# A change to a kernel

A Trainium2 kernel in raw Bass. Each change is traced through the code before it is run; then its result is given, and at the end why.

## The inputs

From the reference program:

~~~python
kernel_name = 'mk_perceiver_d2_seqx_r4_c86b9d'
~~~

The reference program's inputs, by name, type and shape:

~~~text
x: float32 [32, 64, 256]
ctx_768: float32 [32, 256, 192]
mask_BxS2_bk0: bool [32, 256]
L0_xattn_W_q: float32 [256, 512]
L0_xattn_W_k: float32 [192, 512]
L0_xattn_W_v: float32 [192, 512]
L0_xattn_W_o: float32 [512, 256]
L0_xattn_b_o: float32 [256]
L0_attn_wq: float32 [256, 256]
L0_attn_wk_a: float32 [64, 256]
L0_attn_wk_b: float32 [256, 64]
L0_attn_wv_a: float32 [64, 256]
L0_attn_wv_b: float32 [256, 64]
L0_attn_wo: float32 [256, 256]
L0_ffn_weight: float32 [256, 256]
L0_ffn_ln_gamma: float32 [256]
L0_ffn_ln_beta: float32 [256]
L1_xattn_Wq: float32 [256, 256]
L1_xattn_bq: float32 [256]
L1_xattn_Wk: float32 [256, 192]
L1_xattn_bk: float32 [256]
L1_xattn_Wv: float32 [256, 192]
L1_xattn_bv: float32 [256]
L1_xattn_Wo: float32 [256, 256]
L1_xattn_bo: float32 [256]
L1_attn_ln_scale: float32 [256]
L1_attn_ln_bias: float32 [256]
L1_attn_W_hidden: float32 [256, 1024]
L1_attn_b_hidden: float32 [1024]
L1_attn_W_qk: float32 [256, 128]
L1_attn_b_qk: float32 [128]
L1_attn_os_weight: float32 [2, 128]
L1_attn_os_bias: float32 [2, 128]
L1_attn_W_out: float32 [512, 256]
L1_attn_b_out: float32 [256]
L1_ffn_router_w: float32 [160, 256]
L1_ffn_expert_bias: float32 [160]
L1_ffn_w_gate: float32 [160, 128, 256]
L1_ffn_w_down: float32 [160, 256, 128]
L1_ffn_w_gate_shared: float32 [128, 256]
L1_ffn_w_down_shared: float32 [256, 128]
~~~

## The kernel

This version passes the check below. Parts that the changes do not touch are left out, as marked.

~~~python
from contextlib import ExitStack
from math import sqrt
import numpy as np
import concourse.bass as bass
from concourse import mybir
F32 = mybir.dt.float32
I32 = mybir.dt.int32
U32 = mybir.dt.uint32
U8 = mybir.dt.uint8
ALU = mybir.AluOpType
ACT = mybir.ActivationFunctionType
AX = mybir.AxisListType
P = 128
BATCHES, SEQ, DIM = 32, 64, 256
CTX, CDIM = 256, 192
TILES = BATCHES * SEQ // P
H0, D0 = 8, 64
H1, D1 = 16, 16
TOKENS = BATCHES * SEQ
EXPERTS, TOPK, INTER = 160, 8, 128
PAGE = 64
SLOTS = 32
DEEP = SLOTS // 8
PAIRS = TOKENS * TOPK
TURNS = -(-((PAIRS + EXPERTS * (PAGE - 1)) // PAGE) // SLOTS)
PAGES = SLOTS * TURNS
BLOCKS = PAGES // 2
DOUBLES = BLOCKS // 2
UNITS = DOUBLES // 2
AT_SP = 2
ROWS = PAGES * PAGE
CHUNKS = -(-PAGES // P)
PAGE_BITS = 9
NEAR = 4
WIDE = 272
NEG = -3.4028234663852886e38
PERIOD1, PERIOD2 = 26.0, 59.06
ORDER1 = {
    "keys": (-120.86, -12.67, -5.84, 0.77, 1.21),
    "rotate": (1.42, 1.43, 2.09, 2.31),
    "queries": (-28.31, -25.67, -24.35, -14.65, -13.55, -8.04, -6.94, -1.43),
    "keys_out": (0.55, 0.99, 4.74, 5.62),
    "attend": (8.92, 9.81),
    "unit0": (10.25, 10.69, 21.48, 23.47),
    "unit1": (11.79, 15.53, 18.84, 19.50),
    "unit2": (13.55, 16.64, 25.23, 27.87),
    "unit3": (13.77, 18.62, 22.14, 22.36),
    "gather": (21.92, 30.30, 35.58, 37.57, 38.67, 39.99, 40.43, 42.42),
    "latent": (43.30, 43.52, 46.38, 47.26, 47.70, 48.81, 49.91, 50.13, 50.35, 50.79, 51.67),
    "half0": (54.53, 55.42, 56.52, 57.18, 58.28, 58.94, 61.36),
    "clearing": (84.50, 107.19, 129.01, 149.72, 172.86, 196.87, 220.23, 242.04, 267.16, 289.64, 311.89, 332.60, 355.74, 379.31, 402.89, 424.70),
    "half1": (54.97, 57.84, 58.06, 58.72, 59.38, 60.48, 62.03),
    "project": (59.60, 59.82, 62.47, 62.91, 65.11, 66.21, 66.65, 67.09, 67.97, 69.08),
    "prepare": (68.19, 70.18, 70.40, 73.04, 75.03, 75.25),
    "keys_values": (357.94, 431.75, 436.82, 438.58, 441.45, 442.10, 442.11, 446.96, 461.28, 505.13),
    "contexts": (-117.99, 28.75, 30.08),
    "contexts_out": (29.86, 31.40, 34.26),
}
ORDER2 = {
    "keys_values": (-42.97, 143.67, 151.25, 161.85, 162.60, 166.38, 166.39, 173.20, 177.37, 180.02),
    "stage_c": (114.52, 117.55, 127.77, 129.67, 132.32, 132.70, 137.62, 139.13, 139.89, 142.92, 147.84),
    "scores0": (180.40,),
    "softmax2": (181.53, 186.46, 213.71, 216.36),
    "softmax1": (180.78, 184.94, 191.00, 197.81),
    "softmax0": (179.26, 184.56, 204.63, 209.93),
    "softmax3": (182.29, 193.65, 201.22, 208.41),
    "mix": (189.48, 212.96, 220.53, 223.94, 227.72, 229.61, 231.51, 231.89, 238.70),
    "softmax4": (196.30, 199.71, 218.26, 219.01),
    "scores1": (192.51,),
    "softmax5": (197.43, 205.38, 207.28, 212.20),
    "softmax7": (200.84, 209.55, 214.85, 224.69),
    "softmax6": (205.76, 217.12, 222.04, 228.10),
    "stage_e": (236.81, 253.84, 259.14, 262.55, 270.12, 271.64, 274.29, 275.80, 276.56, 276.94, 278.45, 278.83, 279.21, 281.86, 282.62, 283.37, 284.13, 286.40, 287.92, 288.30, 290.19, 292.84, 293.97, 295.11, 303.44),
    "stage_f": (300.79, 301.55, 302.30, 304.20, 305.71, 307.23, 311.01, 316.69, 320.48, 322.37, 332.59, 339.41, 343.95, 346.60, 352.28, 376.51, 377.64, 388.62, 391.27, 410.58),
    "count_pages": (333.73,),
    "common_in": (963.70, 1108.32, 1171.92, 1185.18, 1357.43, 1441.86, 1506.98, 1604.65),
    "order_pages": (1289.67, 1305.95, 1428.23, 1450.95, 1555.44, 1588.75),
    "common_turn": (1123.84, 1140.50, 1153.75, 1198.05, 1293.83, 1305.19, 1328.28, 1356.68),
    "common_up": (1135.58, 1151.48, 1276.42, 1326.01, 1338.13, 1352.13, 1481.23, 1489.18),
    "common_down": (1189.72, 1215.84, 1371.44, 1418.39, 1491.45, 1532.34, 1620.55, 1625.48),
    "common_out": (1199.18, 1316.55, 1327.15, 1449.43, 1463.44, 1477.83, 1636.08, 1782.97),
}
class Chain:
    def __init__(self, nc, ctx, eng, name):
        self.eng, self.sem, self.n = eng, ctx.enter_context(nc.semaphore(name)), 0
    def link(self, ins):
        self.n += 1
        ins.then_inc(self.sem, 1)
        self.eng.wait_ge(self.sem, self.n)
    def reset(self):
        if self.n:
            self.eng.sem_clear(self.sem)
        self.n = 0
def constants():
    ident = np.eye(P, dtype=np.float32)
    inv = 1.0 / 10000.0 ** (np.arange(0, D1, 2, dtype=np.float32) / D1)
    ang = np.arange(H1, dtype=np.float32)[:, None] * inv[None, :].astype(np.float32)
    rope = np.stack([np.cos(ang), np.sin(ang)]).astype(np.float32).reshape(1, 2 * P)
    return {
        "c_ident": ident, "c_head": (np.arange(P)[:, None] // D1 % 2 == np.arange(2)[None, :]).astype(np.float32), "c_rope": rope,
        "c_half": (np.arange(P)[:, None] // 64 == np.arange(2)[None, :]).astype(np.float32).repeat(D1, axis=1),
        "c_tri": np.triu(np.ones((P, P), np.float32), 1),
        "c_ones": np.ones((P, P), np.float32),
        "c_page": np.arange(CHUNKS * P, dtype=np.float32).reshape(CHUNKS, P).T,
        "c_pages": np.arange(PAGES, dtype=np.float32)[None, :],
        "c_owner": np.where(np.arange(EXPERTS) < EXPERTS - 1, 1.0, 1.0 - EXPERTS).astype(np.float32)[None, :],
        "c_pairs": ((np.arange(TILES)[None, :, None] * P + np.arange(P)[:, None, None]) * TOPK
                    + np.arange(TOPK)[None, None, :]).astype(np.uint32).reshape(P, TILES * TOPK),
    }
def bc(ap, axis, n):
    shape = list(ap.shape)
    shape[axis] = n
    return ap.broadcast_to(shape)
def phase2_weights(a, sb):
    loads = []
    def const(dst, src):
        loads.append((dst, src))
    def weights(name, rows, cols, p=P):
        w = sb(name, [p, rows // p, cols])
        const(w[:, :, :], a[name].rearrange("(c p) n -> p c n", p=p))
        return w
    def spread(name, n):
        w = sb(name, [P, n])
        const(w[:, :], bc(a[name].rearrange("(a n) -> a n", a=1), 0, P))
        return w
    def column(name, n):
        w = sb(name, [P, n])
        const(w[:, :], a[name])
        return w
    wf = weights("wf", DIM, DIM)
# ... lines 131 to 154 left out
    def __init__(self, nc, sem, name, plan):
        self.name, self.plan = name, plan
        self.sem = {e: sem(f"{name}_{e}") for e in ("pe", "dve", "act", "pool")}
        self.per, self.at = plan.get(name, ({e: 0 for e in self.sem}, {}))
        self.n, self.seen = {}, {}
    def done(self, i, e, ins, event):
        n = self.n.setdefault(i, {k: 0 for k in self.sem})
        n[e] += 1
        assert self.at.get(event, (e, n[e])) == (e, n[e]) and not any(v[e] for k, v in self.n.items() if k > i), (self.name, event, i)
        self.seen[event] = (e, n[e])
        self.plan[self.name] = (n, self.seen)
        ins.then_inc(self.sem[e], 1)
    def wait(self, eng, events, i):
        if i >= 0:
            e, k = max(self.at.get(event, ("pe", 1)) for event in ([events] if isinstance(events, str) else events))
            eng.wait_ge(self.sem[e], i * self.per[e] + k)
def weave(parts, order):
    due = []
    for start, name, part in parts:
        next(part)
        due.append([start + order[name][0], len(due), start, part, 0, order[name]])
    while due:
        due.sort()
        first = due[0]
        if next(first[3], due) is due:
            due.remove(first)
        else:
            first[4] += 1
            first[0] = max(first[0], first[2] + first[5][first[4]])
def later_keys(nc, a, G, D, bank, cT, kT, vv, weights, s_ctx):
    pe, act, sp = nc.tensor, nc.scalar, nc.sync
    wka, wkb, wva, wvb, bkd = weights
    def keys_values(i, banks_free=None):
# ... lines 188 to 225 left out
def phase2(nc, a, turns, keys_values, routes, rings, sem, bank, X, XN, ident, small, dchain, pool_waits, resident, kT, vv, qs, qb, bg2, sc):
    tops, rates, spots, table, xs_d, xf_d = routes
    ex, pT, xw, slot_id, w, xgT, (hidden, h), s_rows, s_table, s_w = rings
    pe, dve, act, pool, sp = nc.tensor, nc.vector, nc.scalar, nc.gpsimd, nc.sync
    ph = ExitStack()
    with ph:
        def sb(name, shape, dt=F32):
            return ph.enter_context(nc.sbuf_tensor(name, shape, dt))
        def pair(name, shape, dt=F32):
            return [sb(f"{name}{z}", shape, dt) for z in range(2)]
# ... lines 236 to 250 left out
        both = sb("bothC", [P, 512])
# ... lines 252 to 270 left out
        before = pair("before", [P, EXPERTS])
# ... lines 272 to 288 left out
        pool.memset(origin[:, :], 1.0).then_inc(s_set, 1)
        pool.memset(counts[:, :, :], 0.0).then_inc(s_set, 1)
        pool.memset(ends[1][:, :], 0.0).then_inc(s_set, 1)
        for z in range(2):
            pool.memset(xw[z][:, :, DIM:WIDE], 0.0).then_inc(s_set, 1)
        last_row = pool.to_reg(ROWS - 1)
        pe.transpose(bank[6][0:1, 0:P], sc[:, 7:8], ident[:, :]).then_inc(s_max, 1)
        dve.memset(ones_e[:, :], 1.0).then_inc(s_set, 1)
        dve.memset(lift[:, :], -1.0).then_inc(s_set, 1)
        dve.wait_ge(s_max, 1)
        dve.tensor_reduce(sc[0:1, 3:4], bank[6][0:1, 0:P], AX.X, ALU.max).then_inc(s_max, 1)
        pe.wait_ge(s_max, 2)
        pe.matmul(bank[7][:, 0:1], ones[0:1, 0, :], sc[0:1, 3:4], start=True, stop=True).then_inc(s_max, 1)
        dve.wait_ge(s_max, 3)
        link(dve.tensor_copy(sc[:, 2:3], bank[7][:, 0:1]))
        link(dve.reciprocal(sc[:, 3:4], sc[:, 2:3]))
        dve.tensor_scalar(sc[:, 5:6], sc[:, 2:3], float(np.float32(128.0 - 1e-5)) / 128, None, ALU.mult)
        link(dve.tensor_scalar(sc[:, 3:4], sc[:, 3:4], 128.0, None, ALU.mult))
        dve.tensor_scalar(sc[:, 4:5], sc[:, 2:3], sc[:, 1:2], 1.0 / 128, ALU.mult, ALU.mult)
        link(dve.tensor_scalar(sc[:, 6:7], sc[:, 5:6], -1.0, None, ALU.mult))
        dve.tensor_tensor(sc[:, 4:5], sc[:, 4:5], sc[:, 3:4], ALU.mult).then_inc(s_set, 1)
        for e in (pe, dve, pool):
            e.wait_ge(s_set, 11)
        dchain.reset()
        C, D, E, F, R, G = turns
        V, W, Y = (Count(nc, sem, n) for n in ("common_turn", "common_up", "common_down"))
        def halves(b):
            return b[:, 0:2 * P].rearrange("p (c n) -> p c n", c=2)
        def mean_var(S, i, st, x, name, scale=1.0, shift=1e-5):
            link(dve.bn_stats(st[:, 0:6], x))
            link(dve.bn_aggr(st[:, 6:8], st[:, 0:6]))
            S.done(i, "dve", dve.tensor_scalar(st[:, 8:9], st[:, 7:8], scale, shift, ALU.mult, ALU.add), name)
        def power(st):
            return pool.tensor_tensor(st[:, 9:10], st[:, 8:9], small[:, 0:1], ALU.pow)
        def stage_c(i):
            z = i % 2
            yield
            C.wait(pe, "qx", i - 1)
            D.wait(pe, "norm", i - 2)
            for c in range(2):
                last = pe.transpose(bank[4][:, c * P:(c + 1) * P], XN[:, i, c * P:(c + 1) * P], ident[:, :])
            C.done(i, "pe", last, "xqT")
            yield
            C.wait(dve, "xqT", i)
            C.wait(dve, "yc", i - 1)
            C.done(i, "dve", dve.tensor_scalar(xqT[:, :, :], halves(bank[4]), sc[:, 5:6], sc[:, 6:7], ALU.min, ALU.max), "xqTe")
            yield
            C.wait(pe, "xqTe", i)
            for c in range(2):
                last = pe.matmul(bank[4][:, DIM:512], xqT[:, c, :], tern[:, c, :], start=(c == 0), stop=(c == 1))
            C.done(i, "pe", last, "yc")
            yield
            C.wait(dve, "yc", i)
            C.wait(dve, "xb", i - 1)
            C.done(i, "dve", dve.scalar_tensor_tensor(out=x3[:, :], in0=bank[4][:, DIM:512], scalar=sc[:, 4:5], in1=X[:, i, :],
                                                      op0=ALU.mult, op1=ALU.add), "x3")
            C.wait(dve, "x3", i)
            mean_var(C, i, stC, x3[:, :], "var")
            yield
            C.wait(pool, "var", i)
            C.done(i, "pool", power(stC), "rstd")
            yield
            C.wait(dve, "rstd", i)
            C.wait(dve, "xnT", i - 1)
            C.done(i, "dve", dve.tensor_scalar(xnC[:, :], x3[:, :], stC[:, 6:7], stC[:, 9:10], ALU.subtract, ALU.mult), "xn")
            yield
            E.wait(pool, "x4", i - 2)
            C.wait(pool, "x3", i)
            C.done(i, "pool", pool.tensor_tensor(xbC[z][:, :], x3[:, :], bod[:, :], ALU.add), "xb")
            yield
            C.wait(pe, "xn", i)
            for c in range(2):
                last = pe.transpose(bank[4][:, c * P:(c + 1) * P], xnC[:, c * P:(c + 1) * P], ident[:, :])
            C.done(i, "pe", last, "xnT")
            yield
            C.wait(act, "xnT", i)
            C.wait(act, "q", i - 1)
            C.done(i, "act", act.copy(xT[:, :, :], halves(bank[4])), "xT")
            yield
            C.wait(pe, "xT", i)
            C.wait(pe, "x3", i)
            for m in range(2):
                for c in range(2):
                    last = pe.matmul(bank[4][:, DIM + m * P:DIM + (m + 1) * P], wqd[:, c, m * P:(m + 1) * P], xT[:, c, :],
                                     start=(c == 0), stop=(c == 1))
            C.done(i, "pe", last, "q")
            yield
            C.wait(act, "q", i)
            D.wait(act, "s1", i - 2)
            for m in range(2):
                src = bank[4][:, DIM + m * P:DIM + (m + 1) * P].rearrange("p (b t) -> p b t", b=2)
                for h in range(2):
                    last = act.activation(qx[z][:, m, :, h, :], src, ACT.Identity, bias=qb[:, m, h:h + 1], scale=qs[:, h:h + 1])
            C.done(i, "act", last, "qx")
        def scores(i, m):
            z = i % 2
            yield
            if m == 0:
                C.wait(pe, "qx", i)
                for name in ("k0e", "k1e", "v0e", "v1e"):
                    G.wait(pe, name, i)
            for b in range(2):
                for hp in range(4):
                    if m and b == 0:
                        D.wait(pe, f"e{hp}", i)
                    rows = slice(32 * hp, 32 * hp + 32)
                    last = pe.matmul(bank[hp][:, 256 * b:256 * b + 256], qx[z][rows, m, b, :, :].rearrange("p h t -> p (h t)"),
                                     kT[z][rows, m, 256 * b:256 * b + 256], start=True, stop=True)
            D.done(i, "pe", last, f"s{m}")
        def softmax(i, u):
            m, hp, bk = u // 4, u % 4, bank[4 + u % 2]
            yield
            D.wait(dve, f"s{m}", i)
            D.wait(dve, f"e{u}", i - 1)
            D.done(i, "dve", dve.tensor_reduce(nm[:, u, :], bank[hp][:, :].rearrange("p (b n) -> p b n", b=2), AX.X, ALU.max, negate=True), f"m{u}")
            yield
            D.wait(act, f"m{u}", i)
            D.wait(act, f"pT{u}", i - 1)
# ... lines 407 to 420 left out
            for q in range(4):
                last = pe.transpose(bk[:, q * P:(q + 1) * P], ex[:, u, q * P:(q + 1) * P], ident[:, :])
            D.done(i, "pe", last, f"pT{u}")
            yield
# ... lines 425 to 428 left out
        def mix(i):
# ... lines 430 to 446 left out
            for m in range(2):
                for b in range(2):
                    last = pe.transpose(bank[5][:, (2 * m + b) * P:(2 * m + b + 1) * P], recx[:, m, b, :], ident[:, :])
            D.done(i, "pe", last, "recT")
            yield
# ... lines 452 to 483 left out
        def stage_e(j):
# ... lines 485 to 511 left out
            for c in range(2):
                last = pe.transpose(bank[6][:, c * P:(c + 1) * P], xnE[:, 1, c * P:(c + 1) * P], ident[:, :])
            E.done(j, "pe", last, "xnT")
            yield
# ... lines 516 to 622 left out
        def grow(j):
            R.wait(pool, "spot", j)
            R.wait(pool, "ids", j - 1)
            pool.tensor_scalar(grown[:, 0, :], need[:, :], float(PAGE), None, ALU.mult)
            step(pool.tensor_tensor(grown[:, 1, :], more[:, :], fresh[:, 1, :], ALU.mult))
            pool.tensor_tensor(room[:, :], room[:, :], grown[:, 0, :], ALU.add)
            pool.tensor_tensor(lift[:, :], lift[:, :], grown[:, 0, :], ALU.add)
            R.done(j, "pool", pool.tensor_tensor(origin[:, :], origin[:, :], grown[:, 1, :], ALU.add), "grown")
        def stage_f(j):
# ... lines 632 to 635 left out
            for c in range(2):
                last = pe.transpose(bank[7][:, c * P:(c + 1) * P], xw[z][:, 0, c * P:(c + 1) * P], ident[:, :])
            F.done(j, "pe", last, "xfT")
            yield
# ... lines 640 to 709 left out
        def count_pages(j):
            yield
            few, many = P * TOPK * j // PAGE, (P * TOPK * (j + 1) + EXPERTS * (PAGE - 1)) // PAGE
            unsure = [c for c in range(CHUNKS) if P * (c + 1) > few and P * c < many]
            for n, c in enumerate(unsure):
                last = dve.scalar_tensor_tensor(out=(late[:, :], spot[:, 0, :])[n % 2], in0=ends[j % 2][:, 1:], scalar=page[:, c:c + 1],
                                                in1=owner[:, :] if j < TILES - 1 else ones_e[:, :], op0=ALU.is_le, op1=ALU.mult, accum_out=counts[:, c, j:j + 1])
                if n % 2 and c < unsure[-1]:
                    link(last)
            R.done(j, "dve", last, "counted")
            R.wait(dve, "counted", j)
        def order_pages():
# ... lines 722 to 734 left out
            for c in range(CHUNKS):
                last = pe.matmul(bank[7][:, c * P:(c + 1) * P], bc(keys[:, 0, c:c + 1], 1, P), ident[:, :], start=True, stop=True)
            last.then_inc(s_pages, 1)
            yield
# ... lines 739 to 769 left out
        def common_in():
            for n in range(TILES // 2):
                yield
                if n == 0:
                    D.wait(sp, [f"pT{u}" for u in range(8)], TILES - 1)
                V.wait(sp, "pe", n - 3)
                for z in range(2):
                    sp.wait_ge(s_xf[z], (n + 1) * 16)
                sp.dma_start(ex[:, 5 + n % 3, :].rearrange("p (g n) -> p g n", g=2), xf_d.rearrange("(q g p) n -> q p g n", g=2, p=P)[n]).then_inc(s_common[n % 3], 16)
        def common_turn():
            for n in range(TILES // 2):
# ... lines 781 to 785 left out
                for z in range(2):
                    for c in range(2):
                        last = pe.transpose(bank[n % 2][:, c * DIM + z * P:c * DIM + (z + 1) * P], ex[:, 5 + n % 3, z * DIM + c * P:z * DIM + (c + 1) * P], ident[:, :])
                V.done("pe", last)
                V.wait(act, "pe", n)
                W.wait(act, "pe", n - 2)
                V.done("act", act.copy(ex[:, n % 2, :], bank[n % 2][:, :]))
        def common_up():
            for n in range(TILES // 2):
                yield
                V.wait(pe, "act", n)
                W.wait(pe, "act", n - 2)
                for c in range(2):
                    last = pe.matmul(bank[2 + n % 2][:, 0:DIM], wgs[:, c, :], ex[:, n % 2, c * DIM:(c + 1) * DIM], start=(c == 0), stop=(c == 1))
                W.done("pe", last)
                W.wait(act, "pe", n)
                Y.wait(act, "pe", n - 2)
                W.done("act", act.activation(ex[:, 4, n % 2 * DIM:n % 2 * DIM + DIM], bank[2 + n % 2][:, 0:DIM], ACT.Silu))
        def common_down():
            for n in range(TILES // 2):
                yield
                if n == 0:
                    D.wait(pe, "norm", TILES - 1)
                    E.wait(pe, ("x4", "x5"), TILES - 1)
                W.wait(pe, "act", n)
                Y.wait(pe, "dve", n - 3)
                for z in range(2):
                    at = n % 2 * DIM + z * P
                    last = pe.matmul(bank[4 + n % 3][:, z * DIM:(z + 1) * DIM], ex[:, 4, at:at + P], wds[:, 0, :], start=True, stop=True)
                Y.done("pe", last)
        def common_out():
            for n in range(TILES // 2):
                yield
                Y.wait(dve, "pe", n)
                Y.done("dve", dve.tensor_tensor(X[:, 2 * n:2 * n + 2, :], bank[4 + n % 3][:, :].rearrange("p (g n) -> p g n", g=2), X[:, 2 * n:2 * n + 2, :], ALU.add))
# ... lines 821 to 833 left out
    def __init__(self, nc, sem, name):
        self.sem = {e: sem(f"{name}_{e}") for e in ("pe", "dve", "act")}
    def done(self, e, ins):
        ins.then_inc(self.sem[e], 1)
    def wait(self, eng, e, b):
        if b >= 0:
            eng.wait_ge(self.sem[e], b + 1)
def load_numbers(nc, engine, words, m, n):
    return nc.values_load_multi_w_load_instructions(words[0:1, 8 * m:8 * m + n], engines=[engine])[1]
def load_weights(nc, a, which, m, w, s_w):
    for k in range(8):
        nc.sync.dma_start(w[m % DEEP * 8 + k], a["wexp"][bass.ds(which[k], 1)].rearrange("a p n -> (a p) n"),
                          bounds_check="skip_entire_dma").then_inc(s_w[m % DEEP], 16)
def experts(nc, a, sem, bank, ident, table, xs_d, y_d, X, tops, rates, spots, wts, spare, rings, dchain, out):
    pe, dve, act, pool, sp = nc.tensor, nc.vector, nc.scalar, nc.gpsimd, nc.sync
    FLIP, DOWN, AHEAD, WEIGHED, EARLY = 1, 2, 4, 12, 3
    FETCHED, RESULTS, HELD = 16, 6, 2
    ex, pT, xw, slot_id, w, xgT, (hidden, h), s_rows, s_table, s_w = rings
    ph = ExitStack()
    with ph:
        xg = ph.enter_context(nc.sbuf_tensor("xg", [P, FETCHED, 2, WIDE], F32))
        y = ph.enter_context(nc.sbuf_tensor("y", [P, RESULTS, 2, DIM], F32))
        zw = ph.enter_context(nc.sbuf_tensor("zw", [P, TILES, TOPK], F32))
        total = ph.enter_context(nc.sbuf_tensor("total", [P, 4, TILES], F32))
        junk = ph.enter_context(nc.sbuf_tensor("junk", [P, 2, EXPERTS], F32))
# ... lines 859 to 864 left out
        T, U, V, D = (Count(nc, sem, n) for n in ("turn", "up", "flip", "down"))
# ... lines 866 to 868 left out
        def room_for(queue, m):
            for gone in range(2 * m - FETCHED, 2 * m + 2 - FETCHED):
                if gone >= 0:
                    queue.wait_ge(s_y[gone % RESULTS], (gone // RESULTS + 1) * 32)
                    T.wait(queue, "pe", gone)
        def fetch(queue, m, g, half, page):
            queue.dma_start(xg[half * PAGE:(half + 1) * PAGE, (2 * m + g // 2) % FETCHED, g % 2, :], pages[bass.ds(page, 1)].rearrange("a p n -> (a p) n"),
                            bounds_check="skip_entire_dma").then_inc(s_g[m % (FETCHED // 2)], 16)
        def at_sp(m):
            return 4 if m < EARLY else AT_SP
        def rows_sp(m):
            page = load_numbers(nc, mybir.EngineType.SP, table[1], m, 4)
            room_for(sp, m)
            for k in range(at_sp(m)):
                fetch(sp, m, k // 2, k % 2, page[k])
        def load(m):
            which = load_numbers(nc, mybir.EngineType.SP, table[0], m, 8)
            D.wait(sp, "pe", 2 * (m - DEEP) + 1)
            load_weights(nc, a, which, m, w, s_w)
        def rows_act(m):
            page = load_numbers(nc, mybir.EngineType.Activation, table[1], m, 8)
            room_for(act, m)
            for k in range(at_sp(m), 8):
                fetch(act, m, k // 2, k % 2, page[k])
        def turn(m):
            pe.wait_ge(s_g[m % (FETCHED // 2)], (m // (FETCHED // 2) + 1) * 128)
            for d in (2 * m, 2 * m + 1):
                bk = bank[d % 2]
                T.wait(pe, "dve", d - 2)
                for c in range(2):
                    for g in range(2):
                        last = pe.transpose(bk[:, (2 * c + g) * P:(2 * c + g + 1) * P], xg[:, d % FETCHED, g, c * P:(c + 1) * P], ident[:, :])
                T.done("pe", last)
                T.wait(dve, "pe", d)
                U.wait(dve, "pe", m - HELD)
                T.done("dve", dve.tensor_copy(xgT[d % 4], bk[:, :]))
# ... lines 905 to 919 left out
        def flip(m):
            bk = bank[4 + m % 2]
            U.wait(pe, "act", m)
            V.wait(pe, "dve", m - 2)
            for g in range(4):
                last = pe.transpose(bk[:, g * P:(g + 1) * P], hidden[m % HELD][:, g * P:(g + 1) * P], ident[:, :])
            V.done("pe", last)
            V.wait(dve, "pe", m)
            D.wait(dve, "pe", 2 * (m - HELD) + 1)
            V.done("dve", dve.tensor_copy(h[m % HELD], bk[:, :]))
        def down(m):
            V.wait(pe, "dve", m)
            for d in (2 * m, 2 * m + 1):
                bk, n = bank[6 + d % 2], d % RESULTS
                D.wait(pe, "dve", d - 2)
                for g in range(2):
                    for half in range(2):
                        at = (2 * (d % 2) + g) * P + half * PAGE
                        last = pe.matmul(bk[half * PAGE:(half + 1) * PAGE, g * DIM:(g + 1) * DIM], h[m % HELD][:, at:at + PAGE],
                                         w[m % DEEP * 8 + 4 * (d % 2) + 2 * g + half][:, DIM:2 * DIM], start=True, stop=True)
                D.done("pe", last)
                D.wait(dve, "pe", d)
                if d >= RESULTS:
                    dve.wait_ge(s_y[n], d // RESULTS * 32)
                D.done("dve", dve.tensor_copy(y[:, n, :, :].rearrange("p g n -> p (g n)"), bk[:, :]))
                D.wait(pool, "dve", d)
                for g in range(2):
                    who = xg[:, d % FETCHED, g, DIM:DIM + 1].bitcast(U32)
                    pool.indirect_dma_start(out=y_d, out_offset=bass.IndirectOffsetOnAxis(ap=who, axis=0), in_=y[:, n, g, :],
                                            in_offset=None, bounds_check=last_pair, oob_is_err=False).then_inc(s_y[n], 16)
        def weigh(b):
            t, k = divmod(b, WEIGHED)
            if t >= TILES:
                return
            if k == 0:
                link(dve.tensor_scalar(rates[:, t, :], rates[:, t, :], -3.0e38, None, ALU.max))
            if k < TOPK:
                last = dve.scalar_tensor_tensor(out=junk[:, k % 2, :], in0=spots[:, t, :], scalar=tops[:, t, k:k + 1], in1=rates[:, t, :],
                                                op0=ALU.is_equal, op1=ALU.mult, accum_out=zw[:, t, k:k + 1])
                if k % 2:
                    link(last)
                if (t, k) == (TILES - 1, TOPK - 1):
                    link(dve.reciprocal(zw[:, :, :], zw[:, :, :]))
                    link(dve.tensor_reduce(total[:, 0, :], zw[:, :, :], AX.X, ALU.add))
                    link(dve.tensor_scalar(total[:, 1, :], total[:, 0, :], -1.0, 1e-9, ALU.mult, ALU.add))
                    link(dve.reciprocal(total[:, 2, :], total[:, 1, :]))
                    link(dve.tensor_scalar(total[:, 3, :], total[:, 2, :], -2.5, None, ALU.mult))
                    dve.tensor_tensor(wts[:, :, :], zw[:, :, :], bc(total[:, 3, :].rearrange("p (t o) -> p t o", o=1), 2, TOPK),
                                      ALU.mult).then_inc(s_wts, 1)
        def spread(n):
            if n == 0:
                act.wait_ge(s_wts, 1)
                D.wait(act, "pe", DOUBLES - 1)
            t, k = diags[n // TOPK], n % TOPK
            act.activation(diag[n], ident[:, :], ACT.Copy, scale=wts[:, t, k:k + 1]).then_inc(s_diag, 1)
        for z in range(2):
            sp.wait_ge(s_rows[z], 16 * TOPK * TILES // 2)
            act.wait_ge(s_rows[z], 16 * TOPK * TILES // 2)
        for m in range(EARLY):
            rows_act(m)
        rows_sp(0)
        for m in range(UNITS):
            load(m)
            if m + 1 < UNITS:
                rows_sp(m + 1)
        for m in range(UNITS + DOWN):
            if m < UNITS:
                turn(m)
            if DOWN <= m:
                down(m - DOWN)
            if FLIP <= m < UNITS + FLIP:
                flip(m - FLIP)
            if m < UNITS:
                up(m)
                for n in range(min(2 * m + EARLY, m + AHEAD), min(2 * m + 2 + EARLY, m + 1 + AHEAD, UNITS)):
                    rows_act(n)
                for b in range(4 * m, 4 * m + 4):
                    weigh(b)
        g = [xg[:, 4 * z:4 * z + 4, :, :].rearrange("p d g n -> p (d g n)")[:, 0:TOPK * DIM] for z in range(4)]
        g += [buf[:, 4 * z:4 * z + 4, :].rearrange("p u n -> p (u n)") for buf in (ex, pT) for z in range(2)]
        RING = len(g)
        g = [v.rearrange("p (k n) -> p k n", k=TOPK) for v in g]
        s_row, used = s_w, [TURNS * 128] * DEEP + [0] * (RING - DEEP)
        s_sum = [sem(f"s_sum{z}") for z in range(2)]
        s_mix, s_copy, s_late, s_joined = sem("s_mix"), sem("s_copy"), sem("s_late_rows"), sem("s_joined")
        mine = y_d.rearrange("(t p k) n -> t p k n", t=TILES, p=P)
        outs = out.rearrange("(t p) n -> t p n", p=P)
        place = {t: sums[:t].count(sums[t]) for t in range(TILES)}
        for queue in (sp, act):
            for n in range(RESULTS):
                queue.wait_ge(s_y[n], 32 * ((DOUBLES - n - 1) // RESULTS + 1))
        for t in range(TILES):
            gone = t - RING
            if gone >= 0:
                if sums[gone] == "p":
                    sp.wait_ge(s_mix, place[gone] + 1)
                else:
                    sp.wait_ge(s_sum[place[gone] % 2], (place[gone] // 2 + 1) * TOPK)
            queue = act if t < RING and t % 2 else sp
            if t < TILES - 1:
                queue.dma_start(g[t % RING], mine[t]).then_inc(s_row[t % RING], 16)
            else:
                queue.dma_start(g[t % RING][:, 0:TOPK // 2, :], mine[t][:, 0:TOPK // 2, :]).then_inc(s_row[t % RING], 16)
                queue.dma_start(g[t % RING][:, TOPK // 2:TOPK, :], mine[t][:, TOPK // 2:TOPK, :]).then_inc(s_late, 16)
        for n in range(len(diag)):
            spread(n)
        for t in diags:
            n, bk = place[t], bank[place[t] % 4]
            pe.wait_ge(s_diag, (n + 1) * TOPK)
            if n >= 4:
                pe.wait_ge(s_copy, n - 3)
            pe.matmul(bk[:, 0:DIM], ident[:, :], X[:, t, :], start=True, stop=False)
            pe.wait_ge(s_row[t % RING], used[t % RING] + (t // RING + 1) * 16)
            mine_k = TOPK // 2 if t == TILES - 1 else TOPK
            for k in range(mine_k):
                last = pe.matmul(bk[:, 0:DIM], diag[n * TOPK + k], g[t % RING][:, k, :], start=False, stop=(k == mine_k - 1))
# ... lines 1036 to 1077 left out
    def load(group, name, shape, dst, src):
        buf = sb(name, shape)
        groups[group].append((dst(buf), src))
        return buf
# ... lines 1082 to 1104 left out
def phase1(nc, a, plan, keys_values, sem, bank, X, XN, ident, head, small, dchain, resident, loads, prepared, sc, amaxes, xs_d):
    pe, dve, act, pool, sp = nc.tensor, nc.vector, nc.scalar, nc.gpsimd, nc.sync
    ph = ExitStack()
    with ph:
        def sb(name, shape, dt=F32):
            return ph.enter_context(nc.sbuf_tensor(name, shape, dt))
        def pair(name, shape, dt=F32):
            return [sb(f"{name}{z}", shape, dt) for z in range(2)]
# ... lines 1113 to 1115 left out
        qs, qb, bg2, both = prepared
# ... lines 1117 to 1133 left out
        oT = sb("oTA", [P, 4, P])
        x1 = pair("x1", [P, DIM])
        stB = sb("stB", [P, 16])
        xnB = sb("xnB", [P, DIM])
# ... lines 1138 to 1158 left out
        def fetch(queue, group):
            for dst, src in groups[group]:
                queue.dma_start(dst, src).then_inc(s_group[group], 16)
        def fetched(eng, group):
            eng.wait_ge(s_group[group], 16 * len(groups[group]))
        act.dma_start(X[:, 0, :], xs[:, 0, :]).then_inc(s_first, 16)
        act.dma_start(ident[:, :], a["c_ident"]).then_inc(s_id, 16)
        fetch(act, "q")
        groups["o"].append((head[:, :], a["c_head"]))
# ... lines 1168 to 1174 left out
        K, Q, A, N, B = (Turns(nc, sem, n, plan) for n in ("K", "Q", "A", "N", "B"))
        def mean_var(S, i, st, x, name, scale=1.0, shift=1e-5):
            link(dve.bn_stats(st[:, 0:6], x))
            link(dve.bn_aggr(st[:, 6:8], st[:, 0:6]))
            S.done(i, "dve", dve.tensor_scalar(st[:, 8:9], st[:, 7:8], scale, shift, ALU.mult, ALU.add), name)
        def power(st):
            return pool.tensor_tensor(st[:, 9:10], st[:, 8:9], small[:, 0:1], ALU.pow)
# ... lines 1182 to 1212 left out
        def keys_out(i):
            z = i % 2
            for m in range(4):
                yield
                K.wait(act, f"k{m}", i)
                A.wait(act, "s1", i - 2)
                K.done(i, "act", act.copy(kT[z][:, m, :], bank[m][:, :]), f"k{m}e")
# ... lines 1220 to 1250 left out
        def contexts_out(i):
            for q in range(3):
                yield
                eng, en, copy = ((act, "act", act.copy), (dve, "dve", dve.tensor_copy))[q % 2]
                N.wait(eng, ("c0", "c1", "cx")[q], i)
                N.wait(eng, "o", i - 1)
                N.done(i, en, copy(cx[:, q, :], bank[q][:, :]), f"c{q}e")
        def queries(i):
# ... lines 1259 to 1283 left out
            for c in range(2):
                last = pe.transpose(bank[4][:, c * P:(c + 1) * P], xnA[:, c * P:(c + 1) * P], ident[:, :])
            Q.done(i, "pe", last, "xnT")
            yield
# ... lines 1288 to 1303 left out
            if i == 0:
                fetched(pool, "m")
            N.wait(pool, "x1", i - 2)
            Q.done(i, "pool", pool.tensor_tensor(xb[z][:, :], X[:, i, :], bo[:, :], ALU.add), "xb")
        def unit(i, j):
# ... lines 1309 to 1334 left out
            elif j == 1:
                N.wait(pe, "x1", i - 1)
            else:
                A.wait(pe, f"pT{j - 2}e", i)
            for n in range(2):
                for c in range(2):
                    at = (2 * n + c) * P
                    last = pe.transpose(bank[4 + j % 2][:, at:at + P], sm[:, j, n, c * P:(c + 1) * P], ident[:, :])
            A.done(i, "pe", last, f"pT{j}")
            yield
# ... lines 1345 to 1365 left out
        def gather(i):
# ... lines 1367 to 1405 left out
            for m in range(4):
                last = pe.transpose(bank[5][:, m * P:(m + 1) * P], oA[:, m * P:(m + 1) * P], ident[:, :])
            N.done(i, "pe", last, "oT")
            yield
# ... lines 1410 to 1421 left out
            Q.wait(dve, "xb", i)
            N.done(i, "dve", dve.tensor_tensor(x1[z][:, :], bank[5][:, 0:DIM], xb[z][:, :], ALU.add), "x1")
        def latent(i):
            z = i % 2
            yield
            N.wait(dve, "x1", i)
            mean_var(B, i, stB, x1[z][:, :], "var")
            yield
            B.wait(pool, "var", i)
# ... lines 1431 to 1433 left out
            B.wait(dve, "xnT", i - 1)
            B.done(i, "dve", dve.tensor_scalar(xnB[:, :], x1[z][:, :], stB[:, 6:7], stB[:, 9:10], ALU.subtract, ALU.mult), "xn")
            yield
            B.wait(pe, "xn", i)
            B.wait(pe, "ot", i - 1)
            for c in range(2):
                last = pe.transpose(bank[6][:, c * P:(c + 1) * P], xnB[:, c * P:(c + 1) * P], ident[:, :])
            B.done(i, "pe", last, "xnT")
            yield
# ... lines 1443 to 1493 left out
        def half(i, f):
# ... lines 1495 to 1498 left out
                if c == 1:
                    B.wait(pe, "kx", i)
                for m in range(2):
                    for b in range(2):
                        at = 256 * f + P * m
                        last = pe.matmul(bank[6 + c % 2][64 * b:64 * b + 64, at:at + P], qTB[rows, m, 64 * b:64 * b + 64],
                                         kx[rows, m, b, :, :].rearrange("p h n -> p (h n)"), start=True, stop=True)
                B.done(i, "pe", last, f"s{c}")
            for c in (2 * f, 2 * f + 1):
                yield
                src = bank[6 + c % 2][:, 256 * f:256 * f + 256].rearrange("p (h n) -> p h n", h=4)
                B.wait(dve, f"s{c}", i)
                link(dve.tensor_reduce(negm[:, c, :], src, AX.X, ALU.max, negate=True))
                B.wait(dve, f"pT{f}", i - 1)
                B.done(i, "dve", dve.tensor_tensor(pB[:, c, :].rearrange("p (h n) -> p h n", h=4), src,
                                                   bc(negm[:, c, :].rearrange("p (h o) -> p h o", o=1), 2, 64), ALU.add), f"d{c}")
            yield
            B.wait(act, f"d{2 * f + 1}", i)
            blk = pB[:, 2 * f:2 * f + 2, :].rearrange("p c n -> p (c n)")
            B.done(i, "act", act.activation(blk, blk, ACT.Exp, scale=0.25), f"e{f}")
            yield
            B.wait(dve, f"e{f}", i)
            B.done(i, "dve", dve.tensor_reduce(sumB[:, 2 * f:2 * f + 2, :].rearrange("p c h -> p (c h)"),
                                               pB[:, 2 * f:2 * f + 2, :].rearrange("p c (h n) -> p (c h) n", h=4), AX.X, ALU.add), f"sum{f}")
            yield
            B.wait(pe, f"e{f}", i)
            B.wait(pe, f"d{f + 2}", i)
            for n in range(4):
                c, m = 2 * f + n // 2, n % 2
                last = pe.transpose(bank[6 + f][:, n * P:(n + 1) * P], pB[:, c, m * P:(m + 1) * P], ident[:, :])
            B.done(i, "pe", last, f"pT{f}")
            yield
            B.wait(act, f"pT{f}", i)
            B.wait(act, "pv", i - 1)
            B.done(i, "act", act.copy(pTB[:, 4 * f:4 * f + 4, :], bank[6 + f][:, :].rearrange("p (n q) -> p n q", n=4)), f"pT{f}e")
        def project(i):
            z = i % 2
            yield
            B.wait(dve, ("sum0", "sum1"), i)
            B.done(i, "dve", dve.reciprocal(recB[:, :, :], sumB[:, :, :]), "rec")
            yield
            B.wait(pool, "rec", i)
            B.wait(pool, "recT", i - 1)
            for m in range(2):
                last = pool.tensor_copy(recx[:, m, :, :, :], bc(recB[:, :, 2 * m:2 * m + 2].rearrange("p c (h o) -> p c h o", o=1), 3, D1))
            B.done(i, "pool", last, "recx")
            yield
            B.wait(pe, "pT0e", i)
            B.wait(pe, "pT1e", i)
            for m in range(2):
                for b in range(2):
                    for c in range(4):
                        u, n = 4 * m + c, 4 * (c // 2) + 2 * (c % 2) + m
                        last = pe.matmul(bank[6][32 * c:32 * c + 32, P * m + 64 * b:P * m + 64 * b + 64], vx[:, b, u, :],
                                         pTB[:, n, 64 * b:64 * b + 64], start=True, stop=True)
            B.done(i, "pe", last, "pv")
            B.wait(pe, "recx", i)
            for m in range(2):
                last = pe.transpose(bank[7][:, m * P:(m + 1) * P], recx[:, m, :, :, :].rearrange("p c h d -> p (c h d)"), ident[:, :])
            B.done(i, "pe", last, "recT")
            yield
            B.wait(act, "recT", i)
            B.wait(act, "ot", i - 1)
            B.done(i, "act", act.copy(recT[:, :], bank[7][:, 0:DIM]), "recTe")
            yield
            B.wait(dve, "pv", i)
            B.wait(dve, "recTe", i)
            B.wait(dve, "yp", i - 1)
            B.done(i, "dve", dve.tensor_tensor(oTB[:, :, :].rearrange("p m n -> p (m n)"), bank[6][:, 0:DIM], recT[:, :], ALU.mult), "ot")
            yield
            B.wait(pe, "ot", i)
            B.wait(pe, "recTe", i)
            for c in range(2):
                last = pe.matmul(bank[7][:, 0:DIM], oTB[:, c, :], wos[:, c, :], start=(c == 0), stop=(c == 1))
            B.done(i, "pe", last, "yp")
            yield
            B.wait(dve, "yp", i)
            B.done(i, "dve", dve.tensor_tensor(X[:, i, :], bank[7][:, 0:DIM], x1[z][:, :], ALU.add), "x2")
            B.wait(dve, "x2", i)
            mean_var(B, i, stB, X[:, i, :], "var3", 1.0 + 1e-3, 1e-8)
            yield
            B.wait(pool, "var3", i)
            B.done(i, "pool", power(stB), "rstd3")
            yield
            link(dve.scalar_tensor_tensor(out=t3[:, 0, :], in0=X[:, i, :], scalar=stB[:, 6:7], in1=gam[:, :], op0=ALU.subtract, op1=ALU.mult))
            yield
            B.wait(dve, "rstd3", i)
            link(dve.scalar_tensor_tensor(out=XN[:, i, :], in0=t3[:, 0, :], scalar=stB[:, 9:10], in1=bet[:, :], op0=ALU.mult, op1=ALU.add))
            B.done(i, "dve", dve.tensor_reduce(amaxes[:, i:i + 1], XN[:, i, :], AX.X, ALU.max, apply_absolute_value=True), "xn3")
        def clearing():
            for i in range(TILES):
                yield
                if i == 0:
                    act.wait_ge(s_setup, 5)
                act.dma_start(spaces[i], bc(zeros[:, :].rearrange("p (q m) -> p q m", q=1), 1, ROWS // TOKENS)).then_inc(s_clear, 16)
        def rotate():
            yield
            cos, sin = rope[:, 0:P], rope[:, P:2 * P]
            for n, (dst, src, np_) in enumerate(((wqs[:, 0, :], wraw[:, 0, :], P), (wqs[:, 1, :], wraw[:, 1, :], P), (wlb[0:64, :], wraw[0:64, 2, :], 64))):
                yield
                if n == 0:
                    fetched(dve, "o")
                s4 = src.rearrange("p (n t) -> p t n", t=2)
                d4 = dst.rearrange("p (n t) -> p t n", t=2)
                tmp, tmp2 = t3[0:np_, 0, 0:P], t3[0:np_, 0, P:2 * P]
                dve.tensor_tensor(tmp, s4[:, 1, :], sin[0:np_], ALU.mult)
                link(dve.tensor_tensor(tmp2, s4[:, 0, :], cos[0:np_], ALU.mult))
                dve.tensor_tensor(d4[:, 0, :], tmp2, tmp, ALU.subtract)
                tmp, tmp2 = t3[0:np_, 1, 0:P], t3[0:np_, 1, P:2 * P]
                dve.tensor_tensor(tmp, s4[:, 0, :], sin[0:np_], ALU.mult)
                link(dve.tensor_tensor(tmp2, s4[:, 1, :], cos[0:np_], ALU.mult))
                link(dve.tensor_tensor(d4[:, 1, :], tmp2, tmp, ALU.add))
            dve.memset(idle[:, 1:2], 0.0).then_inc(s_rot, 1)
        def prepare():
            yield
            for e in (dve, pe):
                e.wait_ge(s_load, 16 * len(loads))
            dve.tensor_reduce(sc[:, 0:1], wf[:, :, :], AX.XY, ALU.add, apply_absolute_value=True).then_inc(s_prep, 1)
            dve.tensor_scalar(bqd[:, :], bqd[:, :], 0.25, None, ALU.mult).then_inc(s_prep, 1)
            dve.tensor_scalar(bqk[:, :], bqk[:, :], 0.5, None, ALU.mult)
            dve.tensor_scalar(qs[:, :], head[:, :], 0.25, None, ALU.mult)
            dve.tensor_scalar(bg2[:, :], bg[:, :], 0.5, None, ALU.mult)
            for c in range(2):
                last = dve.tensor_scalar(both[:, c, :], cones[:, 0, :], bvd[:, c:c + 1], None, ALU.mult)
            last.then_inc(s_prep, 1)
            yield
            B.wait(pe, "x2", 0)
            pe.wait_ge(s_prep, 3)
            pe.matmul(bank[7][:, 256:257], cones[:, 0, :], sc[:, 0:1], start=True, stop=True)
            for c in range(2):
                last = pe.matmul(bank[7][:, 0:DIM], both[:, c, :], wod[:, c, :], start=(c == 0), stop=(c == 1))
            last.then_inc(s_prep, 1)
            yield
            dve.wait_ge(s_prep, 4)
            link(dve.tensor_scalar(sc[:, 1:2], bank[7][:, 256:257], 1.0 / (DIM * DIM), None, ALU.mult))
            dve.tensor_tensor(bod[:, :], bank[7][:, 0:DIM], bod[:, :], ALU.add).then_inc(s_prep, 1)
            yield
            link(dve.tensor_scalar(sc[:, 5:6], sc[:, 1:2], 1e-5, None, ALU.add))
            link(dve.reciprocal(sc[:, 6:7], sc[:, 5:6]))
            for m in range(2):
                dve.tensor_scalar(qb[:, m, :], head[:, :], bqd[:, m:m + 1], None, ALU.mult)
            yield
            link(dve.tensor_scalar(wtmp[:, :, :], wf[:, :, :], sc[:, 6:7], None, ALU.mult))
            link(dve.tensor_scalar(tern[:, :, :], wtmp[:, :, :], 0.5, None, ALU.is_gt))
            yield
            link(dve.tensor_scalar(wtmp[:, :, :], wtmp[:, :, :], -0.5, None, ALU.is_lt))
            link(dve.tensor_tensor(tern[:, :, :], tern[:, :, :], wtmp[:, :, :], ALU.subtract))
        def banks_free():
            A.wait(pe, "t3", TILES - 1)
            for q in range(3):
                N.wait(pe, f"c{q}e", TILES - 1)
        parts = [(0.0, "keys_values", keys_values(0, banks_free))] + [(0.0, p.__name__, p()) for p in (clearing, rotate, prepare)]
        for i in range(TILES):
            at = i * PERIOD1
            parts += [(at, p.__name__, p(i)) for p in (keys, keys_out, contexts, contexts_out, queries, attend, gather, latent, project)]
            parts += [(at, f"unit{j}", unit(i, j)) for j in range(4)] + [(at, f"half{f}", half(i, f)) for f in range(2)]
        weave(parts, ORDER1)
        B.wait(dve, "xn3", TILES - 1)
        dve.tensor_reduce(sc[:, 7:8], amaxes[:, :], AX.X, ALU.max).then_inc(s_prep, 1)
        pe.wait_ge(s_prep, 6)
        sp.wait_ge(s_clear, 16 * TILES)
        dchain.reset()
    nc.all_engine_barrier()
def program(nc, a, out, plan):
    ctx = ExitStack()
    with ctx:
        dve, pool = nc.vector, nc.gpsimd
        def sb(name, shape, dt=F32):
            return ctx.enter_context(nc.sbuf_tensor(name, shape, dt))
        bank = [ctx.enter_context(nc.psum_tensor(f"bank{k}", [P, 512], F32)) for k in range(8)]
        def sem(name):
            return ctx.enter_context(nc.semaphore(name))
        X = sb("X", [P, TILES, DIM])
        XN = sb("XN", [P, TILES, DIM])
        amaxes = sb("amaxes", [P, TILES])
        ident = sb("ident", [P, P])
        head = sb("head", [P, 2])
        small = sb("small", [P, 16])
        dchain = Chain(nc, ctx, dve, "dve_chain")
        pool_waits = Chain(nc, ctx, pool, "pool_waits")
        wts = sb("wts", [P, TILES, TOPK])
        xs_d = nc.dram_tensor("xs_d", (ROWS, WIDE), F32, kind="Internal").ap()
        xf_d = nc.dram_tensor("xf_d", (TOKENS, DIM), F32, kind="Internal").ap()
        y_d = nc.dram_tensor("y_d", (PAIRS, DIM), F32, kind="Internal").ap()
        resident, loads = phase2_weights(a, sb)
        sc = sb("sc", [P, 8])
        prepared = (sb("qs", [P, 2]), sb("qb", [P, 2, 2]), sb("bg2", [P, 4]), sb("both", [P, 2, P]))
        turns = [Turns(nc, sem, n, plan) for n in "CDEFRG"]
        cT, kT, vv = [sb("cT20", [P, 2, 512])], [sb("kTC0", [P, 2, 512])], [sb("vvC0", [P, 4, DIM])]
        keys_values = later_keys(nc, a, turns[5], turns[1], bank, cT, kT, vv, resident[4:8] + resident[9:10], [sem(f"s_ctx2{z}") for z in range(2)])
        phase1(nc, a, plan, keys_values, sem, bank, X, XN, ident, head, small, dchain, resident, loads, prepared, sc, amaxes, xs_d)
        cT.append(sb("cT21", [P, 2, 512]))
        kT.append(sb("kTC1", [P, 2, 512]))
        vv.append(sb("vvC1", [P, 4, DIM]))
        tern, bh = resident[0], resident[15]
        tops, spots = sb("tops", [P, TILES, TOPK]), sb("spots", [P, TILES, EXPERTS])
        rates = XN[:, :, 0:EXPERTS]
        ex, pT = sb("ex", [P, 8, 512]), sb("pTC", [P, 8, 512])
        xw = [sb(f"xw{z}", [P, TOPK, WIDE]) for z in range(2)]
        slot_id = [sb(f"slot_id{z}", [P, TOPK], U32) for z in range(2)]
        table = [buf.bitcast(I32)[0:1, 0:PAGES] for buf in (xw[0][:, :, :].rearrange("p k n -> p (k n)")[:, 512 * 3:], tern[:, :, :].rearrange("p c n -> p (c n)"))]
        wf, wh, wout, wqd, wod = resident[1], resident[14], resident[21], resident[2], resident[3]
        flat = lambda buf: buf.rearrange("p m n -> p (m n)")
        spare = [flat(buf) for buf in (cT[0][:, :, :], cT[1][:, :, :], kT[0][:, :, :], kT[1][:, :, :], vv[0][:, :, :], vv[1][:, :, :])]
        w = [pT[:, z, :] for z in range(8)] + [wh[:, z // 2, z % 2 * 512:z % 2 * 512 + 512] for z in range(4)]
        w += [flat(wout[:, 2 * z:2 * z + 2, :]) for z in range(2)] + [flat(buf[:, :, :]) for buf in (wqd, wod, wf)]
        w += [buf[:, 512 * z:512 * z + 512] for buf in spare for z in range(2)]
# ... lines 1706 to 1708 left out
        rings = (ex, pT, xw, slot_id, w, xgT, (hidden, h), [sem(f"s_rows_stored{z}") for z in range(2)], sem("s_table"), [sem(f"s_w{z}") for z in range(8)])
        phase2(nc, a, turns, keys_values, (tops, rates, spots, table, xs_d, xf_d), rings, sem, bank, X, XN, ident, small, dchain, pool_waits, resident,
               kT, vv, *prepared[0:3], sc)
        experts(nc, a, sem, bank, ident, table, xs_d, y_d, X, tops, rates, spots, wts, spare, rings, dchain, out)
def lay_out(i):
    c = np.ascontiguousarray
# ... lines 1715 to 1749 left out
def kernel(**inputs):
    import concourse.bacc as bacc
    from concourse.bass_utils import run_bass_kernel_spmd
    arrays = lay_out(inputs)
    plan = {}
    for _ in range(2):
        nc = bacc.Bacc("TRN2", target_bir_lowering=False, num_devices=1)
        a = {n: nc.dram_tensor(f"in_{n}", v.shape, mybir.dt.from_np(v.dtype), kind="ExternalInput").ap() for n, v in arrays.items()}
        out = nc.dram_tensor("out", (TOKENS, DIM), F32, kind="ExternalOutput").ap()
        program(nc, a, out, plan)
    r = run_bass_kernel_spmd(nc, [{f"in_{n}": v for n, v in arrays.items()}], core_ids=[0])
    return r.results[0]["out"].reshape(BATCHES, SEQ, DIM)
~~~

## The check

Each version is built for the chip and then run in the instruction-level simulator with its race detector on. The run must end, and the outputs must be finite and agree with the reference within bounds. A version can fail by a data race, a semaphore race, a deadlock, NaN or inf, wrong values, a read of memory that it has not written, or a refusal by the build. The simulator fills memory that was never written with NaN and refuses most reads of bytes that still belong to an earlier tile. The race detector takes semaphore waits and drains, with what follows from them, as order. Queue order serves between TensorE's matmuls and transposes, except in the row-tile case below; on another engine it does not order a compute instruction's write after an earlier compute instruction's read, whatever the distance. It also counts as data races, when nothing orders them, two engines on one PSUM bank and 32-partition quadrant, reads included; two matmuls from different row tiles of one tiling mode into one bank and quadrant; and two Pool instructions in which different Q7 cores both read or both write the same 16 partitions, the cores being counted from each operand's start partition. A wait on an engine's compute instruction covers its earlier compute instructions. Most reads of SBUF or PSUM bytes last written under another tensor's name are refused, padding included.

## Change 1, to the kernel above

~~~diff
--- before.py
+++ after.py
@@ -80,6 +80,9 @@
     "common_down": (1189.72, 1215.84, 1371.44, 1418.39, 1491.45, 1532.34, 1620.55, 1625.48),
     "common_out": (1199.18, 1316.55, 1327.15, 1449.43, 1463.44, 1477.83, 1636.08, 1782.97),
 }
+def keep_busy(nc, where, ident, n):
+    for _ in range(n):
+        nc.tensor.transpose(where[:, 0:P], ident[:, :], ident[:, :])
 class Chain:
     def __init__(self, nc, ctx, eng, name):
         self.eng, self.sem, self.n = eng, ctx.enter_context(nc.semaphore(name)), 0
@@ -333,6 +336,8 @@
             C.wait(dve, "yc", i - 1)
             C.done(i, "dve", dve.tensor_scalar(xqT[:, :, :], halves(bank[4]), sc[:, 5:6], sc[:, 6:7], ALU.min, ALU.max), "xqTe")
             yield
+            if i == 0:
+                keep_busy(nc, bank[5], ident, 6)
             C.wait(pe, "xqTe", i)
             for c in range(2):
                 last = pe.matmul(bank[4][:, DIM:512], xqT[:, c, :], tern[:, c, :], start=(c == 0), stop=(c == 1))
@@ -356,6 +361,8 @@
             C.wait(pool, "x3", i)
             C.done(i, "pool", pool.tensor_tensor(xbC[z][:, :], x3[:, :], bod[:, :], ALU.add), "xb")
             yield
+            if i == 0:
+                keep_busy(nc, bank[5], ident, 20)
             C.wait(pe, "xn", i)
             for c in range(2):
                 last = pe.transpose(bank[4][:, c * P:(c + 1) * P], xnC[:, c * P:(c + 1) * P], ident[:, :])
@@ -982,9 +989,12 @@
             load(m)
             if m + 1 < UNITS:
                 rows_sp(m + 1)
+        keep_busy(nc, bank[7], ident, 50)
         for m in range(UNITS + DOWN):
             if m < UNITS:
                 turn(m)
+            if m == 0:
+                keep_busy(nc, bank[7], ident, 30)
             if DOWN <= m:
                 down(m - DOWN)
             if FLIP <= m < UNITS + FLIP:
@@ -1543,6 +1553,9 @@
                 last = pool.tensor_copy(recx[:, m, :, :, :], bc(recB[:, :, 2 * m:2 * m + 2].rearrange("p c (h o) -> p c h o", o=1), 3, D1))
             B.done(i, "pool", last, "recx")
             yield
+            if i == TILES - 1:
+                N.wait(pe, "x1", i)
+                keep_busy(nc, bank[5], ident, 6)
             B.wait(pe, "pT0e", i)
             B.wait(pe, "pT1e", i)
             for m in range(2):
@@ -1566,6 +1579,8 @@
             B.wait(dve, "yp", i - 1)
             B.done(i, "dve", dve.tensor_tensor(oTB[:, :, :].rearrange("p m n -> p (m n)"), bank[6][:, 0:DIM], recT[:, :], ALU.mult), "ot")
             yield
+            if i == TILES - 1:
+                keep_busy(nc, bank[5], ident, 7)
             B.wait(pe, "ot", i)
             B.wait(pe, "recTe", i)
             for c in range(2):
@@ -1655,6 +1670,7 @@
         weave(parts, ORDER1)
         B.wait(dve, "xn3", TILES - 1)
         dve.tensor_reduce(sc[:, 7:8], amaxes[:, :], AX.X, ALU.max).then_inc(s_prep, 1)
+        keep_busy(nc, bank[5], ident, 24)
         pe.wait_ge(s_prep, 6)
         sp.wait_ge(s_clear, 16 * TILES)
         dchain.reset()
~~~

### Trace

**Step 1. The diff in order.**
- `keep_busy`: a new helper. It issues n PE transposes of `ident` into columns 0:128 of a bank. No increment and no wait.
- `stage_c`, i == 0: 6 transposes into bank 5 before the `xqTe` wait, then 20 into bank 5 before the `xn` wait.
- `experts`: 50 into bank 7 before the unit loop, then 30 into bank 7 after `turn(0)`.
- `project`, i == 15: `N.wait(pe, "x1", 15)` and 6 into bank 5, then 7 into bank 5 before the `ot` wait.
- End of `phase1`: 24 into bank 5 before `pe.wait_ge(s_prep, 6)`.

**Step 2. Operand legality.** `nc.tensor.transpose(where[:, 0:P], ident[:, :], ident[:, :])` takes two [128,128] F32 SBUF operands and gives a [128,128] F32 PSUM output, 512 B per partition inside a 2 KiB bank. This is the form of the kernel's own `pe.transpose(bank[4][:, c * P:...], ..., ident[:, :])`. `nc`, `bank` and `ident` are parameters of `phase1`, `phase2` and `experts`, so every name resolves. `ident` is loaded by `act.dma_start(ident[:, :], a["c_ident"])` and PE has used it for many tiles before the first added call in tile 15. The printed code does not write it again. Identity data is finite. Legal and initialised.

**Step 3. Do the event counts move?** `Turns.done` counts only the instructions handed to it. `keep_busy` never calls `then_inc`, so n[e] and the assertion stay as they were. In the first planning pass, `N.wait` finds no entry and uses the default ("pe", 1); that build is discarded. In the second, `x1` is the DVE event recorded by `gather`. `N` is local to `phase1`, where `project` is nested. The plan is unaffected.

**Step 4. `project(15)`: can the new wait block for ever?** With at = 15 × 26 = 390, the segment with the `pv` matmuls is due at 390 + 62.47 = 452.47. `gather(15)` has its last segment, which holds `N.done(... "x1")`, due at 390 + 42.42 = 432.42. `weave` raises due times monotonically inside a part and takes the smallest, but a part may slip only by its own list, so the gather segments come first. The PE work feeding x1 is therefore already queued ahead of the new wait. Moreover `latent(15)` begins with `N.wait(dve, "x1", i)`, and `project` needs its products anyway. No cycle.

**Step 5. Bank 5 in phase 1: is another engine still on it?** Printed users are `unit` with odd j (`bank[4 + j % 2]`), `gather` oT, and the read `dve.tensor_tensor(x1[z][:, :], bank[5][:, 0:DIM], xb[z][:, :], ALU.add)`. The last of these in tile 15 is x1. Transposes oT, unit pT1 and pT3 precede it, and their evacuations feed it. The added `N.wait(pe, "x1", i)` closes this against DVE. `half` and the rest of `project` use banks 6 and 7; `prepare` uses bank 7.

`keys_values(0)` is also woven here, at 357.94 to 505.13, so it may overlap. Its body is left out. What is printed: `banks_free` waits for `t3` and for c0e, c1e, c2e, the evacuations of banks 0 to 2, and in phase 2 `scores` waits for k0e, k1e, v0e, v1e before writing banks 0 to 3. Four results match four banks, none of them 5. The printed lines show no access to bank 5; the left-out body cannot be judged further.

**Step 6. Second and last phase 1 calls.** The 7 transposes come later on PE than the x1 wait, and so do the 24, which follow the whole weave. Nothing reads bank 5 between. `nc.all_engine_barrier()` ends the phase. Closed.

**Step 7. Bank 5 in `stage_c(0)`.** The added groups sit at the segments due at 127.77 and 139.13. Printed users of bank 5 in phase 2 are `softmax` with odd u, its transposes from 191.00 onward, and `recT` in `mix`. `softmax` on tile 0 begins no earlier than 179.26. So the added writes come first on PE, after the barrier, and no reader exists yet. The later `bk` transposes on PE overwrite columns 0:128, and TensorE matmuls complete in program order (the Trainium skill, TensorE page). Their readers wait for pT{u} or recT, which covers the added ones.

Could stale `has_written` bits hurt? Bank 5's next visible writes are transposes, and matmuls with start=True clear the bank's bits. No accumulation group is open in bank 5 while tile 0's `stage_c` runs; its own groups are in bank 4. Closed.

**Step 8. `experts`, 50 transposes into bank 7.** In the passing code, PE's first bank 7 write is in `down(0)`, d = 1, after waits on `s_g`, T, U and V. The new ones come before all of those. Who read bank 7 last? `stage_f` and `order_pages`: `pe.matmul(bank[7][:, c * P:(c + 1) * P], ...)`, whose readers are in left-out lines. `order_pages` segments run to 1588.75. PE's last visible DVE wait is `Y.wait(pe, "dve", n - 3)` with n = 7, that is `common_out(4)`, due at 1463.44. That wait alone would not cover a bank 7 reader at 1555 or 1588. The question is whether something orders the end of phase 2 before PE enters `experts`.

**Step 9. What is printed about that boundary.** Phase 2's closing lines are left out. `phase1` closes with `nc.all_engine_barrier()`, and phase 2's `ExitStack` frees scratch that `xg`, `y`, `zw` and `junk` may then reuse. SP and ACT fetch into `xg` after printed waits only on `s_rows`; DVE, PE and Pool scratch accesses need covering as well, which a closing barrier would do, although `s_table` could do part of it. No printed line shows a race, and none fully excludes it. This stays the largest uncertainty.

**Step 10. Bank 7 inside `experts`.** m = 0: 50 transposes, `turn(0)` on banks 0 and 1, 30 transposes, `up(0)`. m = 1: `turn(1)`, then `down(0)` writes bank 7 at d = 1 with start=True in both column halves, all on PE. DVE first reads it after `D.wait(dve, "pe", 1)`. No added transpose follows that read, since the second call is guarded by m == 0. Matmul outputs at partitions 0 and 64 differ in column tile, not row tile, so PE queue order serves. `turn(0)`'s DVE copy reads bank 0 or 1, never 7.

**Step 11. Weighing.** All added results are dead data overwritten by PE before any visible read. No semaphore count changes, and the one added wait is satisfiable. The riskiest new access is the 50-transpose run on bank 7 at the start of `experts`, whose closing line is among those left out. In phase 1 the risky access is closed by `N.wait(pe, "x1", i)`. The forecast is a pass; if it fails, the likeliest way is a PSUM race on bank 7 against a late `order_pages` reader.

Verdict before the run: it passes the check (chance of passing: 77 in 100).

### Result

The version passed the check. It also gave the right result on a Trainium2 chip.

## Why change 1 passed

A near version failed with a data race:

~~~text
PsumBankConflict: PSUM bank conflict (core 0): PE WRITE(bank5) and the earlier Activation READ(bank5) both use PSUM bank 5, partitions 0-31, and nothing orders them: the earlier instruction is Activation instruction #485 and engine PE is only synchronized with Activation instructions through #484.
Prior Instruction I-7242 : ACT TensorCopy wait:S[D_pe]>=2 out=[dt.float32@pTC_set+512:[[4096, 128], [1, 512]]] in=[dt.float32@bank5_set:[[512, 128], [1, 512]]]  update:S[D_act]++1
[cut]
~~~

From that version to this one:

~~~diff
--- before.py
+++ after.py
@@ -337,5 +337,5 @@
             C.done(i, "dve", dve.tensor_scalar(xqT[:, :, :], halves(bank[4]), sc[:, 5:6], sc[:, 6:7], ALU.min, ALU.max), "xqTe")
             yield
-            if i < 2:
+            if i == 0:
                 keep_busy(nc, bank[5], ident, 6)
             C.wait(pe, "xqTe", i)
@@ -362,5 +362,5 @@
             C.done(i, "pool", pool.tensor_tensor(xbC[z][:, :], x3[:, :], bod[:, :], ALU.add), "xb")
             yield
-            if i < 2:
+            if i == 0:
                 keep_busy(nc, bank[5], ident, 20)
             C.wait(pe, "xn", i)
~~~

The tightest place is `stage_c`, where `keep_busy` writes bank 5, the bank that `softmax` uses for odd u. The guard `if i == 0:` keeps it right. Tile 0's groups are placed at 127.77 and 139.13, and the first `softmax` transposes into bank 5 come at 191.00. Earlier phase 1 readers are cut off by `nc.all_engine_barrier()`.

The near version had `i < 2`. With `PERIOD2` 59.06, tile 1's groups fall at 186.83 and 198.19. Tile 0's `softmax1` transposes at 191.00 and is evacuated at 197.81. The message names that ACT copy: `wait:S[D_pe]>=2` fits s0 then pT1, and `pTC_set+512` fits u = 1. PE was synchronized only through ACT #484, and the read is #485. The writer is likely the 20-transpose group at 198.19, since the 6 at 186.83 precede pT1; the message gives no PE instruction id.

The deciding rule is in the message and in the Trainium skill's PSUM page: two engines on one bank and quadrant need an order. In `project(15)`, `N.wait(pe, "x1", i)` gives it for the x1 read. What orders bank 7 before the 50 transposes is in left-out lines; the pass shows that it holds in the simulator.

The trace in hindsight. The forecast was right. Step 7 decided it: both tile 0 groups precede the transposes at 191.00.

Step 7 is false in one list: "Printed users of bank 5 in phase 2 are `softmax` with odd u" and `recT`. `common_down` also writes `bank[4 + n % 3]`, which is bank 5 at n = 1, 4 and 7, and `common_out` reads it. These come far later, from 1215.84, so the conclusion stands.

Step 10 is false in its placement of `down(0)`: with `FLIP, DOWN, AHEAD, WEIGHED, EARLY = 1, 2, 4, 12, 3`, m = 1 runs `turn(1)` and `flip(0)`, and `down(0)` runs at m = 2. Both added groups still precede it on PE, so that conclusion stands too.

Step 5's "Four results match four banks, none of them 5" was a guess about left-out `keys_values`. Steps 8 and 9 rested on left-out lines at the end of phase 2. The pass settles both doubts for the checker; which lines close them is not shown. Step 11 ranked bank 7 as riskiest, and the near failure was in bank 5.

To carry over. When dummy TensorE writes are put into a PSUM bank inside software-pipelined code, place them for every tile index the guard admits. Check that no other engine's read of that bank from an earlier tile stands before them without a wait.
